# A change to a kernel

A Trainium2 kernel in Tile. Each change is traced through the code before it is run; then its result is given, and at the end why.

## The kernel

This version passes the check below. Parts that the changes do not touch are left out, as marked.

~~~python
from contextlib import ExitStack, nullcontext
import concourse.bass as bass
import concourse.tile as tile
from concourse import mybir
from concourse._compat import with_exitstack
from concourse.masks import make_identity
FP = mybir.dt.float32
BF = mybir.dt.bfloat16
I32 = mybir.dt.int32
AF = mybir.ActivationFunctionType
ALU = mybir.AluOpType
AX = mybir.AxisListType
PSUM = bass.MemoryType.PSUM
DRAM = bass.MemoryType.DRAM
P = 128
EPS = 1e-5
HC = 32
GT = 4
SB = 2
BASE = 0x40000000
SIGN = -0x80000000
# ... lines 22 to 31 stand in the diff
class Piece:
    def __init__(self, name, start, row, cap, first, second):
        self.name, self.start, self.row, self.n = name, start, row, row * P
        self.cap, self.first, self.second = cap, first, second
# ... lines 36 to 61 left out
):
    nc = tc.nc
    N, D = x.shape
    E = src.shape[0]
    H = gw1.shape[1]
    NX = rw2.shape[1]
    FH = ew1.shape[2]
    CB = D // P
    assert D == 2 * P and H == P and FH == D and rw1.shape[1] == P
    W = D + 2
    NTILE = -(-N // P)
    NGRP = -(-NTILE // GT)
    NBLK = -(-NTILE // SB)
    TROWS = -(-(N + P) // P) * P
    BN = SB * P
    assert N < 1 << LOW
    cold = [Piece("a", 98304, 256, 12, 7, 4), Piece("c", 131072, 512, 23, 12, 9)]
    hot = [Piece("b", 0, 512, 23, 23, 0), Piece("e", 65536, 256, 12, 12, 0)]
# ... lines 80 to 83 left out
    HOT = 12
    READ = [range(0, 6), range(5, HOT)]
    NTHR = NBLK - 1
    def hot_range(blk, i, d):
        p = hot[i]
        per = min(BN, N - blk * BN) / N
        def bound(k, sign):
            at = min(max(E * (P * k / N) ** 0.5 - p.start, 0.0), p.n) * per
            return at + sign * 5 * at**0.5
# ... lines 93 to 98 stand in the diff
        for g in range(NGRP):
            t0 = g * GT
            nt = min(GT, NTILE - t0)
            rows = min(GT * P, N - t0 * P)
            if rows % P:
                assert nt == 1, "the rows that don't fill a tile make a group of their own"
            yield g, t0, nt, rows, min(P, rows)
    const = ctx.enter_context(tc.tile_pool(name="const", bufs=1))
    dram = ctx.enter_context(tc.tile_pool(name="dram", bufs=1, space=DRAM))
    y_rows = dram.tile([N, TERMS * W], BF, name="y_rows")
# ... lines 109 to 114 stand in the diff
    nc.vector.memset(dn, 0.0)
    ident = const.tile([P, P], FP, name="ident")
    make_identity(nc, ident)
    eps_t = const.tile([P, 1], FP, name="eps_t")
    nc.vector.memset(eps_t, EPS)
    ones = const.tile([P, P], FP, name="ones")
    nc.vector.memset(ones, 1.0)
    count = const.tile([P, BN], BF, name="count")
    nc.gpsimd.iota(count, pattern=[[1, BN]], base=0, channel_multiplier=0, allow_small_or_imprecise_dtypes=True)
    thr = const.tile([P, NTHR], FP, name="thr")
    nc.gpsimd.iota(thr, pattern=[[-BN, NTHR]], base=-BN, channel_multiplier=0, allow_small_or_imprecise_dtypes=True)
    nc.vector.tensor_scalar(thr, thr, 0.5, None, op0=ALU.add)
    first_d = const.tile([P, HOT], FP, name="first_d")
    nc.gpsimd.iota(first_d, pattern=[[P, HOT]], base=0, channel_multiplier=0, allow_small_or_imprecise_dtypes=True)
    def column(ap, n, name):
        t = const.tile([P, n], FP, name=name)
# ... lines 131 to 138 stand in the diff
    p_t = ctx.enter_context(tc.tile_pool(name="e_pt", bufs=1, space=PSUM))
    sps = tc.tile_pool(name="s_ps", bufs=2, space=PSUM)
    sq_ps = sps.__enter__()
    wn = ctx.enter_context(tc.tile_pool(name="e_w", bufs=3))
    gp = ctx.enter_context(tc.tile_pool(name="e_g", bufs=GBUF))
    hp1 = ctx.enter_context(tc.tile_pool(name="e_h", bufs=5))
    csp = ctx.enter_context(tc.tile_pool(name="e_c", bufs=HELD))
    srt = tc.tile_pool(name="srt", bufs=1)
    sp_small = srt.__enter__()
    row_i = sp_small.tile([P, 1], I32, name="row_i")
    nc.gpsimd.iota(row_i, pattern=[[0, 1]], base=0, channel_multiplier=1)
# ... lines 150 to 220 left out
    def turned(p, k, name):
        o = pool_of(p).tile([P, p.row], FP, name=f"{name}_{p.name}", bufs=2)
        for c0 in range(0, p.row, 4 * P):
            n = min(4 * P, p.row - c0)
            ps = sq_ps.tile([P, 4 * P], FP, name="turn")
# ... lines 226 to 269 left out
    starts = const.tile([P, len(pieces), NBLK], I32, name="starts")
    nc.vector.memset(starts, 0)
    def starts_of(i0):
        i1, n = i0 + 1, 1
        ps = sq_ps.tile([P, 4 * P], FP, name="turn")
        pc = ps[:, : n * NTHR]
        nc.tensor.matmul(pc, ones, cnts[:, i0:i1], start=True, stop=True)
        for i in range(i0, i1):
            nc.vector.tensor_scalar(
# ... lines 279 to 285 stand in the diff
    nc.scalar.dma_start(gw2_t, gw2)
# ... lines 287 to 294 stand in the diff
    nw = n_work.__enter__()
    groups = list(node_groups())
    def x_load(g):
        if g >= len(groups):
            return None
        _, t0, nt, rows, r = groups[g]
        xs = nw.tile([P, GT, D], FP, name=f"xs{g % 2}", bufs=2)
        nc.sync.dma_start(xs[:r, :nt], x[t0 * P : t0 * P + rows].rearrange("(t p) d -> p t d", p=r))
        return xs
    few = [nw.tile([P, NFEW], I32, name=nm) for nm in ("src_c", "dst_c")]
# ... lines 305 to 312 left out
    before = const.tile([P, P], BF, name="before")
    other = const.tile([P, 1], FP, name="other")
    nc.gpsimd.iota(other, pattern=[[0, 1]], base=N, channel_multiplier=1, allow_small_or_imprecise_dtypes=True)
    nc.gpsimd.iota(before, pattern=[[1, P]], base=0, channel_multiplier=-1, allow_small_or_imprecise_dtypes=True)
    nc.vector.tensor_scalar(before, before, 0.0, None, op0=ALU.is_lt)
    zero = nw.tile([P, W], FP, name="zero")
    nc.vector.memset(zero, 0.0)
    def other_loads():
# ... lines 321 to 323 left out
        for t, ap in zip(few, (src, dst)):
            nc.sync.dma_start(t[:, :whole], ap[FEW : FEW + whole * P].rearrange("(p t) -> p t", t=whole))
            if E > FEW + whole * P:
                rest = E - FEW - whole * P
                nc.sync.dma_start(t[:rest, whole:], ap[FEW + whole * P :].rearrange("(p t) -> p t", t=1))
# ... lines 329 to 334 stand in the diff
        mv = nw.tile([P, NTILE, 2], FP, name="mv")
        nc.vector.memset(mv[:, NTILE - 1], 1.0)
        xs = [x_load(g) for g in range(4)]
        for g, t0, nt, rows, r in groups:
            for j in range(nt):
                st = nw.tile([P, 6], FP, name="st", bufs=2)
                nc.vector.bn_stats(st[:r], xs[g][:r, j])
                nc.vector.bn_aggr(mv[:r, t0 + j], st[:r])
                yield 500, 0
            xs.append(x_load(g + 4))
        nc.scalar.activation(rstd_n, mv[:, :, 1], AF.Sqrt, bias=eps_t)
        yield 0, 2500
# ... lines 347 to 354 stand in the diff
    for h in range(P // HC):
        nc.vector.memset(one_head[h * HC : (h + 1) * HC, h * HC : (h + 1) * HC], 1.0)
        nc.vector.memset(head_of[h * HC : (h + 1) * HC, h : h + 1], 1.0)
    nc.vector.scalar_tensor_tensor(centre, one_head, -1.0 / HC, ident, op0=ALU.mult, op1=ALU.add)
# ... lines 359 to 383 left out
    def few_edges():
        got = {}
        def gather(i):
            if i < NFEW:
                r = min(P, E - FEW - i * P)
                gt = gp.tile([P, TERMS, W], BF, name="gt")
                nc.gpsimd.indirect_dma_start(
                    out=gt[:r].rearrange("p k w -> p (k w)"),
                    out_offset=None,
                    in_=y_rows,
                    in_offset=bass.IndirectOffsetOnAxis(ap=few[1][:r, i : i + 1], axis=0),
                )
                got[i] = r, gt
        gather(0)
        gather(1)
        for i in range(NFEW):
# ... lines 400 to 402 left out
            ps = p_t.tile([P, GT * P], FP, name="pT")
# ... lines 404 to 409 left out
            nc.gpsimd.indirect_dma_start(
                out=table,
                out_offset=bass.IndirectOffsetOnAxis(ap=few_row[:r, i : i + 1], axis=0),
                in_=sm[:r],
                in_offset=None,
# ... lines 415 to 418 left out
        for g, t0, nt, rows, r in groups[line::2]:
# ... lines 420 to 477 left out
        def __init__(self, steps, before=()):
            self.steps, self.before, self.due, self.open = steps, before, 0.0, True
    clock = [0.0]
    def run(lines, until=None):
        while True:
# ... lines 483 to 490 left out
            try:
                busy, wait = next(a.steps)
                clock[0] += busy
                a.due = clock[0] + wait
# ... lines 495 to 507 left out
        def load(g):
            if g < len(groups):
                _, t0, nt, rows, r = groups[g]
                xts[g] = hw.tile([P, GT, CB, P], FP, name="xt", bufs=3)
                nc.sync.dma_start(xts[g][:, :nt, :, :r], xnT_d[t0 : t0 + nt, :, :, :r].rearrange("t p c n -> p t c n"))
        load(0)
        yield 0, 3000
        for g, t0, nt, rows, r in groups:
# ... lines 516 to 544 left out
        for g, t0, nt, rows, r in groups:
# ... lines 546 to 578 left out
            s_row = p_t.tile([P, GT * P], FP, name="pT")
# ... lines 580 to 622 left out
        line_d.due = 12000.0
        line_l.due = 16000.0
        for a in line_u[1:]:
            a.before = lines_y
        line_t.before = line_u[0].before = [line_l]
        first_lines = [line_l, line_d] + lines_y + [line_a, line_u[0], line_t]
        while any(a.open for a in first_lines):
# ... lines 630 to 643 left out
        pT = p_t.tile([P, GT * P], FP, name="pT")
# ... lines 645 to 659 left out
    for i, (blk, ps) in enumerate(passes):
# ... lines 661 to 669 left out
    for at, (i, half, j, _, _) in enumerate(steps_c):
# ... lines 671 to 676 left out
    class Cold:
        def __init__(self, sorted_to):
            self.made, self.done, self.loaded, self.sorted_to = 0, 0, 0, sorted_to
            self.wt, self.keys, self.gts, self.hot = {}, {}, {}, {}
            self.sums, self.parts = {}, {}
            self.load(0)
            self.load(1)
        def load(self, i):
            while self.loaded <= min(i, len(passes) - 1):
                blk, ps = passes[self.loaded]
                for p in ps:
                    self.sorted_to(p)
                self.wt[self.loaded] = window_load(blk, ps, "a")
                self.loaded += 1
# ... lines 691 to 696 left out
        def make(self):
# ... lines 698 to 704 left out
            if (i, j) not in self.gts:
                gt = gp.tile([P, TERMS, W], BF, name="gt")
                nc.gpsimd.indirect_dma_start(
# ... lines 708 to 710 left out
                    in_offset=bass.IndirectOffsetOnAxis(ap=dsts[:, j : j + 1], axis=0),
# ... lines 712 to 727 left out
        def step(self):
# ... lines 729 to 738 left out
            if stop:
                blk, ps = passes[i]
# ... lines 741 to 755 left out
    with tc.manual_schedule(engines=ORDERED):
# ... lines 757 to 761 left out
        due = clock[0]
        while line_c.open:
            cold_edges.step()
            clock[0] += 200.0
            due = max(due + 2200.0, clock[0])
            run(beside, due)
    n_work.__exit__(None, None, None)
    wp = ctx.enter_context(tc.tile_pool(name="x_w", bufs=1, side="right"))
    rw1_t = wp.tile([P, CB, P], FP, name="rw1_t")
    nc.scalar.dma_start(rw1_t, rw1.rearrange("(c p) h -> p c h", p=P))
    rw2_t = wp.tile([P, NX], FP, name="rw2_t")
    nc.scalar.dma_start(rw2_t, rw2)
    rb1_t = column(rb1, 1, "rb1_t")
# ... lines 775 to 780 stand in the diff
    for i in range(3):
        ew_t.append(wp.tile([P, NX, CB, D], FP, name=f"ew{i}_t"))
    def expert_loads():
        for e in range(NX):
# ... lines 785 to 790 stand in the diff
    )
    up = ctx.enter_context(tc.tile_pool(name="x_u", bufs=2, side="right"))
    def node_load(nt, r, x_rows, xnT_rows):
        u = up.tile([P, GT, D], FP, name="u")
        nc.sync.dma_start(u[:r, :nt], x_rows.rearrange("(t p) d -> p t d", p=r))
# ... lines 796 to 801 stand in the diff
        _, t0, nt, rows, r = groups[g]
        nodes[g] = node_load(nt, r, x[t0 * P : t0 * P + rows], xnT_d[t0 : t0 + nt])
    line_w = Line(expert_loads())
    beside = [line_w, line_u[1], line_q, line_h, line_a2, line_u[2], line_b, line_u[3], line_b2, line_e]
    with tc.manual_schedule(engines=ORDERED):
        load(0)
        while any(a.open for a in beside):
            cold_edges.step()
            clock[0] += 200.0
            due = max(due + 1300.0, clock[0])
# ... lines 812 to 818 left out
    wk = ctx.enter_context(tc.tile_pool(name="x_work", bufs=2, side="right"))
    hp = ctx.enter_context(tc.tile_pool(name="x_h", bufs=2, side="right"))
    p_x = ctx.enter_context(tc.tile_pool(name="x_ps", bufs=3, space=PSUM))
    p_h = ctx.enter_context(tc.tile_pool(name="h_ps", bufs=2, space=PSUM))
    def bank():
        return p_x.tile([P, GT * P], FP, name="px")
    def bank_h():
        return p_h.tile([P, GT * P], FP, name="ph")
    F32NS, BFNS = 1.67, 112.0
    hot_wt = {}
    def hot_counts(blk):
# ... lines 830 to 840 left out
        nc.vector.tensor_scalar(rd, keys, 8, (1 << BLK - 8) - 1, op0=ALU.logical_shift_right, op1=ALU.bitwise_and)
        rdls, c0 = [], 0
        for p, ds in zip(hot, READ):
            rdl = op1.tile([P, len(ds), p.cap], FP, name=f"rdl_{p.name}")
            nc.vector.tensor_tensor(
                rdl,
                rd[:, None, c0 : c0 + p.cap].to_broadcast([P, len(ds), p.cap]),
                first_d[:, ds[0] : ds[-1] + 1, None].to_broadcast([P, len(ds), p.cap]),
                op=ALU.subtract,
            )
# ... lines 851 to 857 stand in the diff
        ends = {d: (min(a for a, t in enumerate(todo) if t[0] == d), max(a for a, t in enumerate(todo) if t[0] == d)) for d in range(HOT)}
        targets, reads = {}, []
        for a, (d, i, j) in enumerate(todo):
            while len(reads) < min(len(todo), a + 5):
                d1, i1, j1 = todo[len(reads)]
                k = 1
                while k < 4 and len(reads) + k < len(todo) and todo[len(reads) + k] == (d1, i1, j1 + k):
                    k += 1
                rdl, c0 = rdls[i1]
                fr = ohp.tile([P, 4, P], BF, name="fr")
# ... lines 868 to 895 left out
    def hot_sums(blk, u):
        tiles = range(blk * SB, min(NTILE, (blk + 1) * SB))
# ... lines 898 to 900 left out
        cn = yield from hot_counts(blk)
# ... lines 902 to 919 left out
    def add_sums(u, cs, t, r):
        nc.vector.tensor_scalar(dn[:r, t, :], cs[:r, D:], 1e-12, None, op0=ALU.max)
        den = wk.tile([P, 1], FP, name="den")
        nc.vector.reciprocal(den[:r], dn[:r, t, 0:1])
        nc.vector.scalar_tensor_tensor(u[:r], cs[:r, :D], den[:r], u[:r], op0=ALU.mult, op1=ALU.add)
    def node_terms(u, xT, nt, r):
        for j in range(nt):
            pm = bank_h()
            for c in range(CB):
                nc.tensor.matmul(
                    pm[:r, c * P : (c + 1) * P], xT[:, j, c, :r], kv[:, c, :], start=True, stop=True
# ... lines 931 to 937 stand in the diff
            nc.vector.bn_stats(st[:r], u[:r, j, :])
            nc.vector.bn_aggr(mv[:r, j, :], st[:r])
            yield 300
        rstd = wk.tile([P, GT], FP, name="rstd")
        nc.scalar.activation(rstd[:r, :nt], mv[:r, :nt, 1], AF.Sqrt, bias=eps_t[:r])
        nc.vector.reciprocal(rstd[:r, :nt], rstd[:r, :nt])
        f = wk.tile([P, GT, D], FP, name="f", bufs=1)
        for j in range(nt):
            nc.vector.tensor_scalar(
                f[:r, j, :], u[:r, j, :], mv[:r, j, 0:1], rstd[:r, j : j + 1], op0=ALU.subtract, op1=ALU.mult
# ... lines 948 to 954 stand in the diff
                nc.tensor.transpose(pT[:, j * P : j * P + r], f[:r, j, c * P : (c + 1) * P], ident[:r, :r])
            nc.scalar.copy(fT[:, c, :rows], pT[:, :rows])
            yield 1500
        ph = bank()
        for c in range(CB):
            nc.tensor.matmul(ph[:, :rows], rw1_t[:, c, :], fT[:, c, :rows], start=(c == 0), stop=(c == CB - 1))
        rh = wk.tile([P, GT * P], FP, name="rh", bufs=1)
        nc.scalar.activation(rh[:, :rows], ph[:, :rows], AF.Relu, bias=rb1_t)
        yield 3000
        pl = bank()[:, : GT * NX].rearrange("p (t e) -> p t e", e=NX)
        for j in range(nt):
            nc.tensor.matmul(pl[:r, j, :], rh[:, j * P : j * P + r], rw2_t, start=True, stop=True)
        def small(name):
            return wk.tile([P, GT, NX], FP, name=name)[:r, :nt]
        def one(name):
            return wk.tile([P, GT], FP, name=name)[:r, :nt]
        def over(a):
            return a[:, :, None].to_broadcast([r, nt, NX])
        def over_t(a):
            return a[:r, None, :].to_broadcast([r, nt, NX])
        lg = small("lg")
        nc.vector.tensor_tensor(lg, pl[:r, :nt], over_t(rb2_t), op=ALU.add)
        mx = one("mx")
        nc.vector.tensor_reduce(mx, lg, axis=AX.X, op=ALU.max)
        nc.vector.tensor_tensor(lg, lg, over(mx), op=ALU.subtract)
        pr = small("pr")
        nc.scalar.activation(pr, lg, AF.Exp)
        se = one("se")
        nc.vector.tensor_reduce(se, pr, axis=AX.X, op=ALU.add)
        nc.vector.reciprocal(se, se)
# ... lines 985 to 994 stand in the diff
            nc.vector.tensor_reduce(at, hot_e, axis=AX.X, op=ALU.max)
            nc.vector.tensor_tensor(hot_e, hot_e, over(at), op=ALU.is_equal)
            if i == 0:
                nc.vector.scalar_tensor_tensor(pr, hot_e, -4.0, pr, op0=ALU.mult, op1=ALU.add)
            tops.append(top)
            hots.append(hot_e)
            yield 1000
# ... lines 1002 to 1092 stand in the diff
                    yield None
                u, xT = nodes[g]
                yield from node_terms(u, xT, nt, r)
                self.terms = g
                self.next_load()
                for blk in range(t0 // SB, -(-(t0 + nt) // SB)):
# ... lines 1099 to 1128 stand in the diff
            for i in (first, 1 - first):
                took = next(lines[i], None)
                if took is not None:
                    if i == first:
                        self.time[i] += took[1]
                    self.spend(took[0])
# ... lines 1135 to 1141 stand in the diff
        credit = 0.0
        while cold_edges.done < len(steps_c):
            if cold_edges.held() < HELD - 2:
                cold_edges.step()
                work.now += TERMS * BFNS
# ... lines 1147 to 1159 stand in the diff
    found = wk.tile([P, 1], FP, name="found")
    nc.vector.tensor_reduce(found, dn[:, :, 1], axis=AX.X, op=ALU.add)
    total = bank()
    nc.tensor.matmul(total[:, 0:1], ones, found, start=True, stop=True)
    nc.vector.tensor_scalar(worst[:, 6:7], total[:, 0:1], float(E), None, op0=ALU.not_equal)
    any_here = wk.tile([P, 1], FP, name="any_here")
    nc.vector.tensor_reduce(any_here, worst, axis=AX.X, op=ALU.max)
    nc.tensor.matmul(total[:, 1:2], ones, any_here, start=True, stop=True)
    any_bad = wk.tile([P, 1], FP, name="any_bad")
    nc.vector.tensor_scalar(any_bad, total[:, 1:2], 1.0, None, op0=ALU.min)
    nc.vector.tensor_copy(bad, any_bad)
    def edges_again(e0, r):
# ... lines 1172 to 1190 left out
        nc.gpsimd.indirect_dma_start(
            out=gt[:r].rearrange("p k w -> p (k w)"),
            out_offset=None,
            in_=y_rows,
            in_offset=bass.IndirectOffsetOnAxis(ap=d_i[:r], axis=0),
        )
        ps = bank()
# ... lines 1198 to 1201 left out
        nc.gpsimd.indirect_dma_start(
            out=table,
            out_offset=bass.IndirectOffsetOnAxis(ap=row[:r], axis=0),
            in_=sm[:r],
            in_offset=None,
            compute_op=ALU.add,
        )
    def nodes_again(t, r):
        u, xT = node_load(1, r, x[bass.ds(t * P, r)], xnT_d[bass.ds(t, 1)])
        for _ in node_terms(u, xT, 1, r):
            pass
        cs = csp.tile([P, W], FP, name="cs")
        nc.sync.dma_start(cs[:r], table[bass.ds(t * P, r)])
        add_sums(u[:, 0], cs, 0, r)
# ... lines 1216 to 1222 stand in the diff
        nc.vector.memset(zero, 0.0)
        for t in range(TROWS // P):
            nc.sync.dma_start(table[t * P : (t + 1) * P], zero)
# ... lines 1226 to 1256 left out
_OUTS = [((6250, 256), "float32")]
def kernel(**inputs):
# ... lines 1259 to 1265 left out
    for name in _INS:
        a = _np.ascontiguousarray(inputs[name])
        arrays[f"in_{name}_dram"] = a
        args.append(nc.dram_tensor(f"in_{name}_dram", a.shape, _mybir.dt.from_np(a.dtype), kind="ExternalInput").ap())
    for i, (shape, dtype) in enumerate(_OUTS):
        dt = _mybir.dt.from_np(_np.dtype(dtype))
        args.append(nc.dram_tensor(f"out_{i}_dram", shape, dt, kind="ExternalOutput").ap())
# ... lines 1273 to 1275 left out
    got = tuple(r.results[0][f"out_{i}_dram"] for i in range(len(_OUTS)))
    return got[0]
~~~

## The check

Each version is built for the chip and then run in the instruction-level simulator with its race detector on. The run must end, and the outputs must be finite and agree with the reference within bounds. A version can fail by a data race, a semaphore race, a deadlock, NaN or inf, wrong values, a read of memory that it has not written, or a refusal by the build. The simulator fills memory that was never written with NaN and refuses most reads of bytes that still belong to an earlier tile. Tile gives a tile its slot at its first write; tiles of one tag take their slots in the order in which the code first writes them, while other ready work may be reordered; a deadlock over slots is found when the kernel is built. The race detector takes semaphore waits and drains, with what follows from them, as order. Queue order serves between TensorE's matmuls and transposes, except in the row-tile case below; on another engine it does not order a compute instruction's write after an earlier compute instruction's read, whatever the distance. It also counts as data races, when nothing orders them, two engines on one PSUM bank and 32-partition quadrant, reads included; two matmuls from different row tiles of one tiling mode into one bank and quadrant; and two Pool instructions in which different Q7 cores both read or both write the same 16 partitions, the cores being counted from each operand's start partition. A wait on an engine's compute instruction covers its earlier compute instructions. Most reads of SBUF or PSUM bytes last written under another tensor's name are refused, padding included.

## Change 1, to the kernel above

~~~diff
--- before.py
+++ after.py
@@ -22,10 +22,10 @@
 LOW = 13
 TERMS = 3
 HB = 12
-GBUF = 19
+GBUF = 16
 AHEAD = 10
-HELD = 14
-LEAD = 5
+HELD = 13
+LEAD = 4
 LAST = 150000.0
 def signed(bits):
     return bits - (1 << 32) if bits >= 1 << 31 else bits
@@ -93,6 +93,9 @@
         lo = 0 if d == READ[i][0] else int(bound(d, -1) // P)
         hi = p.cap if d == READ[i][-1] else -int(-bound(d + 1, 1) // P)
         return max(0, lo), min(p.cap, hi)
+    CHUNKS = [range(0, 6), range(6, NGRP - 2)]
+    DENSE = range(NGRP - 2, NGRP)
+    SLOT = 2 * P
     def rows_of(t):
         return min(P, N - t * P)
     def node_groups():
@@ -109,6 +112,10 @@
     table = dram.tile([TROWS, W], FP, name="table")
     xnT_d = dram.tile([NTILE, P, CB, P], FP, name="xnT_d")
     lists = {p.name: dram.tile([p.n + p.cap * P], FP, name=f"list_{p.name}") for p in pieces}
+    u_d = dram.tile([NTILE, P, D], FP, name="u_d")
+    f_d = dram.tile([NTILE, P, D], FP, name="f_d")
+    slot_tiles = [(2 * len(gs) * GT * P + NX * (SLOT - 1)) // SLOT for gs in CHUNKS]
+    slot_rows = [dram.tile([n * SLOT, D], FP, name=f"slot_rows{i}") for i, n in enumerate(slot_tiles)]
     yh = const.tile([P, HB, TERMS, W], BF, name="yh")
     kv = const.tile([P, CB, P], FP, name="kv")
     dn = const.tile([P, NTILE, 2], FP, name="dn")
@@ -131,8 +138,8 @@
         with nc.allow_non_contiguous_dma(reason="a vector over partitions"):
             nc.scalar.dma_start(t, ap.rearrange("(n p) -> p n", p=P))
         return t
-    def spread(ap, n, name):
-        t = const.tile([P, n], FP, name=name)
+    def spread(ap, n, name, pool=const):
+        t = pool.tile([P, n], FP, name=name)
         nc.scalar.dma_start(t, bass.AP(tensor=ap.tensor, offset=ap.offset, ap=[[0, P], [1, n]]))
         return t
     p_u = ctx.enter_context(tc.tile_pool(name="e_pu", bufs=2, space=PSUM))
@@ -279,7 +286,7 @@
                 starts[:, i, 1:], pc[:, (i - i0) * NTHR : (i - i0 + 1) * NTHR], -0.5, 0.5 * pieces[i].n,
                 op0=ALU.mult, op1=ALU.add,
             )
-    gw1_t = const.tile([P, CB, H], FP, name="gw1_t")
+    gw1_t = sp_small.tile([P, CB, H], FP, name="gw1_t")
     nc.scalar.dma_start(gw1_t, gw1.rearrange("(c p) h -> p c h", p=P))
     gb1_t = column(gb1, 1, "gb1_t")
     gw2_t = const.tile([P, 1], FP, name="gw2_t")
@@ -287,8 +294,8 @@
     gb2_t = spread(gb2, 1, "gb2_t")
     klw_t = column(klw.rearrange("h o c -> (h o c)"), CB, "klw_t")
     klb_t = column(klb.rearrange("h o c -> (h o c)"), CB, "klb_t")
-    vlw_t = spread(vlw, D, "vlw_t")
-    vlb_t = spread(vlb, D, "vlb_t")
+    vlw_t = spread(vlw, D, "vlw_t", sp_small)
+    vlb_t = spread(vlb, D, "vlb_t", sp_small)
     n_ps = tc.tile_pool(name="n_ps", bufs=1, space=PSUM)
     p_n = n_ps.__enter__()
     n_work = tc.tile_pool(name="n_work", bufs=1, side="right")
@@ -329,6 +336,13 @@
         for t in range(TROWS // P):
             nc.sync.dma_start(table[t * P : (t + 1) * P], zero)
             yield 0, 1000
+        for rows, n in zip(slot_rows, slot_tiles):
+            for t in range(n):
+                nc.sync.dma_start(
+                    rows[t * SLOT : (t + 1) * SLOT].rearrange("(j p) d -> p j d", p=P),
+                    zero[:, None, :D].to_broadcast([P, SLOT // P, D]),
+                )
+                yield 0, 1500
     rstd_n = nw.tile([P, NTILE], FP, name="rstd_n")
     shift_n = nw.tile([P, NTILE], FP, name="shift_n")
     def deviations():
@@ -347,8 +361,8 @@
         nc.vector.reciprocal(rstd_n, rstd_n)
         nc.vector.scalar_tensor_tensor(shift_n, mv[:, :, 0], -1.0, rstd_n, op0=ALU.mult, op1=ALU.mult)
         yield 600, 500
-    one_head = const.tile([P, P], FP, name="one_head")
-    centre = const.tile([P, P], FP, name="centre")
+    one_head = sp_small.tile([P, P], FP, name="one_head")
+    centre = sp_small.tile([P, P], FP, name="centre")
     head_of = const.tile([P, P // HC], FP, name="head_of")
     nc.vector.memset(one_head, 0.0)
     nc.vector.memset(head_of, 0.0)
@@ -775,6 +789,11 @@
     rb2_t = spread(rb2, NX, "rb2_t")
     eb1_t = column(eb1.rearrange("e h -> (e h)"), NX * CB, "eb1_t")
     eb2_t = column(eb2.rearrange("e h -> (e h)"), NX * CB, "eb2_t")
+    eb_rows = []
+    for i, ap in enumerate((eb1, eb2)):
+        t = wp.tile([NX, D], FP, name=f"eb{i}_rows")
+        nc.scalar.dma_start(t, ap)
+        eb_rows.append(t)
     eb3_t = wp.tile([NX, D], FP, name="eb3_t")
     nc.scalar.dma_start(eb3_t, eb3)
     ew_t = []
@@ -785,6 +804,13 @@
             for t, w in zip(ew_t, (ew1, ew2, ew3)):
                 nc.sync.dma_start(t[:, e], w[e].rearrange("(c p) h -> p c h", p=P))
                 yield 0, 4000
+    tri = wp.tile([P, P], BF, name="tri")
+    nc.gpsimd.iota(tri, pattern=[[1, P]], base=0, channel_multiplier=-1, allow_small_or_imprecise_dtypes=True)
+    nc.vector.tensor_scalar(tri, tri, 0.0, None, op0=ALU.is_gt)
+    ones_b = wp.tile([P, P], BF, name="ones_b")
+    nc.vector.memset(ones_b, 1.0)
+    number = wp.tile([P, 1], FP, name="number")
+    nc.gpsimd.iota(number, pattern=[[0, 1]], base=0, channel_multiplier=1, allow_small_or_imprecise_dtypes=True)
     last_first = wp.tile([P, NX], FP, name="last_first")
     nc.gpsimd.iota(
         last_first, pattern=[[-1, NX]], base=NX, channel_multiplier=0, allow_small_or_imprecise_dtypes=True
@@ -796,6 +822,24 @@
         xT = up.tile([P, GT, CB, P], FP, name="xT", bufs=1)
         nc.sync.dma_start(xT[:, :nt, :, :r], xnT_rows[:, :, :, :r].rearrange("t p c n -> p t c n"))
         return u, xT
+    class Chunk:
+        def __init__(self, i, gs):
+            self.groups = gs
+            self.t0, self.n = groups[gs[0]][1], sum(groups[g][2] for g in gs)
+            assert all(groups[g][4] == P for g in gs)
+            self.tiles, self.rows = slot_tiles[i], slot_rows[i]
+            self.made = dram.tile([self.tiles * SLOT, D], FP, name=f"slot_made{i}")
+            self.hots = wp.tile([P, self.n, 2, NX], FP, name=f"hots{i}")
+            self.weight = wp.tile([P, self.n, 2], FP, name=f"weight{i}")
+            self.place = wp.tile([P, self.n, 2], FP, name=f"place{i}")
+            self.pos = wp.tile([P, self.n, 2], I32, name=f"pos{i}")
+            self.sums = wp.tile([P, self.n + 1, NX], FP, name=f"sums{i}")
+            self.expert = wp.tile([P, self.tiles], I32, name=f"expert{i}")
+            self.bias = wp.tile([P, 2 * CB, self.tiles], FP, name=f"bias{i}")
+    chunks = [Chunk(i, gs) for i, gs in enumerate(CHUNKS)]
+    chunk_of = {g: c for c in chunks for g in c.groups}
+    for c in chunks:
+        nc.vector.memset(c.sums[:, 0], 0.0)
     nodes, kept = {}, {}
     last_group = len(groups) - 1
     def load(g):
@@ -851,7 +895,7 @@
             rdls.append((rdl, c0))
             c0 += p.cap
         yield 0, 0
-        cn = op1.tile([P, HOT, BN], BF, name="cn")
+        cn = op1.tile([P, HOT, BN], BF, name="cn", bufs=1)
         todo = [
             (d, i, j) for d in range(HOT) for i, ds in enumerate(READ) if d in ds for j in range(*hot_range(blk, i, d))
         ]
@@ -931,7 +975,7 @@
                 )
             nc.vector.tensor_tensor(u[:r, j, :], pm[:r, :D], u[:r, j, :], op=ALU.add)
             yield 2 * P * F32NS, 2 * P * F32NS
-    def before_experts(u, nt, rows, r, kept):
+    def before_experts(u, nt, rows, r, kept, chunk=None, t0=0):
         mv = wk.tile([P, GT, 2], FP, name="mv")
         for j in range(nt):
             st = wk.tile([P, 6], FP, name="st")
@@ -948,7 +992,9 @@
             )
             yield 200
         yield 3000
-        fT = wk.tile([P, CB, GT * P], FP, name="fT")
+        if chunk is not None:
+            nc.sync.dma_start(f_d[t0 : t0 + nt].rearrange("t p d -> p t d"), f[:r, :nt])
+        fT = wk.tile([P, CB, nt * P], FP, name=f"fT{nt}", bufs=1)
         for c in range(CB):
             pT = bank()
             for j in range(nt):
@@ -985,10 +1031,11 @@
         nc.vector.tensor_tensor(pr, pr, over(se), op=ALU.mult)
         yield 1000
         tops, hots = [], []
+        q0 = 0 if chunk is None else t0 - chunk.t0
         for i in range(2):
             top = one(f"top{i}")
             nc.vector.tensor_reduce(top, pr, axis=AX.X, op=ALU.max)
-            hot_e = small(f"hot{i}")
+            hot_e = small(f"hot{i}") if chunk is None else chunk.hots[:, q0 : q0 + nt, i, :]
             nc.vector.tensor_tensor(hot_e, pr, over(top), op=ALU.is_equal)
             nc.vector.tensor_tensor(hot_e, hot_e, over_t(last_first), op=ALU.mult)
             at = one(f"at{i}")
@@ -1002,91 +1049,252 @@
         e2 = one("e2")
         nc.vector.tensor_tensor(e2, tops[1], tops[0], op=ALU.subtract)
         nc.scalar.activation(e2, e2, AF.Exp)
-        g1 = one("g1")
+        g1 = one("g1") if chunk is None else chunk.weight[:, q0 : q0 + nt, 0]
+        g2 = e2 if chunk is None else chunk.weight[:, q0 : q0 + nt, 1]
         nc.vector.tensor_scalar(g1, e2, 1.0, None, op0=ALU.add)
         nc.vector.reciprocal(g1, g1)
-        nc.vector.tensor_tensor(e2, e2, g1, op=ALU.mult)
+        nc.vector.tensor_tensor(g2, e2, g1, op=ALU.mult)
         gate = wk.tile([P, GT, NX], FP, name="gate")
-        gr = gate[:r, :nt]
+        gr, g_2 = gate[:r, :nt], small("gate2")
         nc.vector.tensor_tensor(gr, hots[0], over(g1), op=ALU.mult)
-        nc.vector.tensor_tensor(hots[1], hots[1], over(e2), op=ALU.mult)
-        nc.vector.tensor_tensor(gr, gr, hots[1], op=ALU.add)
-        kept += [fT, gate]
+        nc.vector.tensor_tensor(g_2, hots[1], over(g2), op=ALU.mult)
+        nc.vector.tensor_tensor(gr, gr, g_2, op=ALU.add)
+        if chunk is not None:
+            both = wk.tile([P, GT, NX], BF, name="both")
+            nc.vector.tensor_tensor(both[:, :nt], hots[0], hots[1], op=ALU.add)
         yield 3000
-    def experts(u, nt, rows, r, kept, into, started=lambda: None):
-        fT, gate = kept
         pT = bank()
         for j in range(nt):
             nc.tensor.transpose(pT[:NX, j * P : j * P + r], gate[:r, j, :], ident[:r, :r])
         gT = wk.tile([NX, GT * P], FP, name="gT", bufs=1)
         nc.scalar.copy(gT[:, :rows], pT[:NX, :rows])
-        yield 1000
-        acc = wk.tile([P, GT, D], FP, name="acc")
-        def pair(j0):
-            return bank().rearrange("p (t d) -> p t d", d=D), range(j0, min(nt, j0 + 2))
+        if chunk is not None:
+            ps = bank()
+            some = both[:, :nt].rearrange("p t e -> p (t e)")
+            nc.tensor.matmul(ps[:, : nt * NX], tri, some, start=True, stop=True)
+            nc.tensor.matmul(ps[:, GT * NX : (GT + nt) * NX], ones_b, some, start=True, stop=True)
+        yield 2000
+        if chunk is not None:
+            for j in range(nt):
+                nc.vector.tensor_tensor(
+                    chunk.sums[:, q0 + j + 1], chunk.sums[:, q0 + j], ps[:, (GT + j) * NX : (GT + j + 1) * NX], op=ALU.add
+                )
+            rank = small("rank")
+            nc.vector.tensor_tensor(
+                rank, ps[:, : nt * NX].rearrange("p (t e) -> p t e", e=NX), chunk.sums[:, q0 : q0 + nt], op=ALU.add
+            )
+            for i in range(2):
+                at = small("at_e")
+                nc.vector.tensor_tensor(at, hots[i], rank, op=ALU.mult)
+                nc.vector.tensor_reduce(chunk.place[:, q0 : q0 + nt, i], at, axis=AX.X, op=ALU.add)
         for j0 in range(0, nt, 2):
-            po, js = pair(j0)
-            for j in js:
+            po = bank().rearrange("p (t d) -> p t d", d=D)
+            for j in range(j0, min(nt, j0 + 2)):
                 nc.tensor.matmul(po[:r, j - j0], gT[:, j * P : j * P + r], eb3_t, start=True, stop=True)
-            for j in js:
-                nc.vector.tensor_tensor(acc[:r, j, :], po[:r, j - j0], u[:r, j, :], op=ALU.add)
-            yield len(js) * D * F32NS
-        started()
-        def layer(name, w, bias, e, ins):
-            h = hp.tile([P, CB, GT * P], FP, name=name)
-            made[name, e] = h
+            for j in range(j0, min(nt, j0 + 2)):
+                nc.vector.tensor_tensor(u[:r, j, :], po[:r, j - j0], u[:r, j, :], op=ALU.add)
+            yield 1500
+        if chunk is None:
+            kept += [fT, gate]
+        else:
+            nc.sync.dma_start(u_d[t0 : t0 + nt].rearrange("t p d -> p t d"), u[:r, :nt])
+            yield 1000
+    MOST = max(c.n for c in chunks)
+    def route(c):
+        q = wk.tile([P, NX], I32, name="q", bufs=1)
+        nc.vector.tensor_scalar(q, c.sums[:, c.n], float(SLOT - 1), None, op0=ALU.add)
+        nc.vector.tensor_scalar(q, q, 8, None, op0=ALU.logical_shift_right)
+        before_e = wk.tile([P, NX + 1], FP, name="before_e", bufs=1)
+        nc.vector.memset(before_e[:, 0:1], 0.0)
+        for e in range(NX):
+            nc.vector.tensor_tensor(before_e[:, e + 1 : e + 2], before_e[:, e : e + 1], q[:, e : e + 1], op=ALU.add)
+        own = wk.tile([P, 2 * MOST, NX], FP, name="own", bufs=1)[:, : 2 * c.n]
+        nc.vector.tensor_tensor(
+            own, c.hots.rearrange("p t i e -> p (t i) e"), before_e[:, None, :NX].to_broadcast([P, 2 * c.n, NX]), op=ALU.mult
+        )
+        at = wk.tile([P, 2 * c.n], FP, name=f"first_at{c.t0}", bufs=1)
+        nc.vector.tensor_reduce(at, own, axis=AX.X, op=ALU.add)
+        nc.vector.scalar_tensor_tensor(
+            at, at, float(SLOT), c.place.rearrange("p t i -> p (t i)"), op0=ALU.mult, op1=ALU.add
+        )
+        nc.vector.tensor_scalar(
+            c.pos.rearrange("p t i -> p (t i)"), at, float(c.tiles * SLOT - 1), 0.0, op0=ALU.min, op1=ALU.max
+        )
+        past = wk.tile([P, 2 * MOST, NX], FP, name="own", bufs=1)[:, : c.tiles, : NX - 1]
+        nc.vector.tensor_tensor(
+            past,
+            count[:, : c.tiles, None].to_broadcast([P, c.tiles, NX - 1]),
+            before_e[:, None, 1:NX].to_broadcast([P, c.tiles, NX - 1]),
+            op=ALU.is_ge,
+        )
+        of = wk.tile([P, c.tiles], FP, name=f"of{c.t0}", bufs=1)
+        nc.vector.tensor_reduce(of, past, axis=AX.X, op=ALU.add)
+        nc.vector.tensor_copy(c.expert, of)
+        hot_t = wk.tile([NX, c.tiles], FP, name=f"hot_t{c.t0}", bufs=1)
+        nc.vector.tensor_scalar(hot_t, of[:NX], number[:NX], None, op0=ALU.is_equal)
+        yield 4000
+        ps = bank()
+        for i in range(2):
             for f in range(CB):
-                ph = bank()
-                for c in range(CB):
-                    nc.tensor.matmul(
-                        ph[:, :rows],
-                        w[:, e, c, f * P : (f + 1) * P],
-                        ins[:, c, :rows],
-                        start=(c == 0),
-                        stop=(c == CB - 1),
+                a = (i * CB + f) * c.tiles
+                nc.tensor.matmul(
+                    ps[:, a : a + c.tiles], eb_rows[i][:, f * P : (f + 1) * P], hot_t, start=True, stop=True
+                )
+        nc.scalar.copy(c.bias.rearrange("p l t -> p (l t)"), ps[:, : 2 * CB * c.tiles])
+        yield 500
+        fs = {}
+        def load(j):
+            if j < c.n:
+                fs[j] = wk.tile([P, D], FP, name="f_again", bufs=4)
+                nc.sync.dma_start(fs[j], f_d[c.t0 + j])
+        load(0)
+        load(1)
+        for j in range(c.n):
+            load(j + 2)
+            for i in range(2):
+                nc.gpsimd.indirect_dma_start(
+                    out=c.rows,
+                    out_offset=bass.IndirectOffsetOnAxis(ap=c.pos[:, j, i : i + 1], axis=0),
+                    in_=fs[j],
+                    in_offset=None,
+                )
+                yield 2500
+        yield 6000
+    def layer(w, ins, n, bias):
+        ph = bank().rearrange("p (c n) -> p c n", n=SLOT)
+        for f in range(CB):
+            for c in range(CB):
+                nc.tensor.matmul(
+                    ph[:, f, :n], w[:, c, f * P : (f + 1) * P], ins[:, c, :n], start=(c == 0), stop=(c == CB - 1)
+                )
+                yield n * F32NS
+        h = hp.tile([P, CB, SLOT], FP, name="h", bufs=3)
+        for f in range(CB):
+            nc.scalar.activation(h[:, f, :n], ph[:, f, :n], AF.Relu, bias=bias(f))
+        return h
+    def last(w, h2, k, r):
+        po = bank().rearrange("p (t d) -> p t d", d=D)
+        for j in range(k):
+            for c in range(CB):
+                nc.tensor.matmul(
+                    po[:r, j], h2[:, c, j * P : j * P + r], w[:, c, :], start=(c == 0), stop=(c == CB - 1)
+                )
+            yield CB * D * F32NS
+        return po
+    def slots(c):
+        rows, turned_in, first_h, second_h, which, own_w = {}, {}, {}, {}, {}, {}
+        def load(i):
+            if i < c.tiles:
+                rows[i] = hp.tile([P, 2, D], FP, name="rows")
+                nc.sync.dma_start(rows[i], c.rows[i * SLOT : (i + 1) * SLOT].rearrange("(j p) d -> p j d", p=P))
+        def weights(i, k):
+            if 0 <= i < c.tiles:
+                own_w[i, k] = hp.tile([P, CB, D], FP, name=f"w{k}", bufs=1)
+                nc.scalar.copy(own_w[i, k][:, None], ew_t[k][:, bass.ds(which[i], 1)])
+        load(0)
+        for i in range(c.tiles + 3):
+            if i < c.tiles:
+                load(i + 1)
+                a = rows.pop(i)
+                pT = bank().rearrange("p (c n) -> p c n", n=SLOT)
+                for j in range(2):
+                    for k in range(CB):
+                        nc.tensor.transpose(pT[:, k, j * P : (j + 1) * P], a[:, j, k * P : (k + 1) * P], ident)
+                    yield 2 * P * F32NS
+                turned_in[i] = hp.tile([P, CB, SLOT], FP, name="turned_in")
+                nc.scalar.copy(turned_in[i], pT)
+                which[i] = nc.scalar.value_load(c.expert[0:1, i : i + 1], min_val=0, max_val=NX - 1)
+            if 0 <= i - 1 < c.tiles:
+                a = i - 1
+                first_h[a] = yield from layer(own_w.pop((a, 0)), turned_in.pop(a), SLOT, lambda f: c.bias[:, f, a : a + 1])
+            weights(i, 0)
+            if 0 <= i - 2 < c.tiles:
+                b = i - 2
+                second_h[b] = yield from layer(
+                    own_w.pop((b, 1)), first_h.pop(b), SLOT, lambda f: c.bias[:, CB + f, b : b + 1]
+                )
+            weights(i - 1, 1)
+            if 0 <= i - 3 < c.tiles:
+                b = i - 3
+                po = yield from last(own_w.pop((b, 2)), second_h.pop(b), 2, P)
+                y = hp.tile([P, 2, D], FP, name="y")
+                nc.scalar.copy(y, po)
+                nc.sync.dma_start(c.made[b * SLOT : (b + 1) * SLOT].rearrange("(j p) d -> p j d", p=P), y)
+            weights(i - 2, 2)
+    def combined(c):
+        yield 6000
+        got, us = {}, {}
+        def gather(a):
+            if a < 2 * c.n:
+                got[a] = hp.tile([P, D], FP, name="got", bufs=4)
+                nc.gpsimd.indirect_dma_start(
+                    out=got[a],
+                    out_offset=None,
+                    in_=c.made,
+                    in_offset=bass.IndirectOffsetOnAxis(ap=c.pos[:, a // 2, a % 2 : a % 2 + 1], axis=0),
+                )
+        def load(j):
+            if j < c.n:
+                us[j] = hp.tile([P, D], FP, name="us", bufs=4)
+                nc.sync.dma_start(us[j], u_d[c.t0 + j])
+        load(0)
+        load(1)
+        for a in range(3):
+            gather(a)
+            yield 2500
+        for j in range(c.n):
+            load(j + 2)
+            u = us.pop(j)
+            for i in range(2):
+                gather(2 * j + i + 3)
+                nc.vector.scalar_tensor_tensor(
+                    u, got.pop(2 * j + i), c.weight[:, j, i : i + 1], u, op0=ALU.mult, op1=ALU.add
+                )
+                yield 2500
+            a = (c.t0 + j) * P
+            nc.sync.dma_start(out[a : a + P], u)
+    def experts(u, nt, r, kept, into):
+        fT, gate = kept
+        todo = [(j, min(2, nt - j), e) for j in range(0, nt, 2) for e in range(NX)]
+        first_h, second_h = {}, {}
+        for i in range(len(todo) + 2):
+            if i < len(todo):
+                j, k, e = todo[i]
+                n = (k - 1) * P + r
+                first_h[i] = yield from layer(
+                    ew_t[0][:, e], fT[:, :, j * P : j * P + n], n, lambda f: eb1_t[:, e * CB + f : e * CB + f + 1]
+                )
+            if 0 <= i - 1 < len(todo):
+                j, k, e1 = todo[i - 1]
+                second_h[i - 1] = yield from layer(
+                    ew_t[1][:, e1], first_h.pop(i - 1), (k - 1) * P + r, lambda f: eb2_t[:, e1 * CB + f : e1 * CB + f + 1]
+                )
+            if i >= 2:
+                j, k, e2 = todo[i - 2]
+                po = yield from last(ew_t[2][:, e2], second_h.pop(i - 2), k, r)
+                for a in range(k):
+                    nc.vector.scalar_tensor_tensor(
+                        u[:r, j + a], po[:r, a], gate[:r, j + a, e2 : e2 + 1], u[:r, j + a], op0=ALU.mult, op1=ALU.add
                     )
-                    yield rows * F32NS
-                bc = bias[:, e * CB + f : e * CB + f + 1]
-                nc.scalar.activation(h[:, f, :rows], ph[:, :rows], AF.Relu, bias=bc)
-        def last(e):
-            h2 = made.pop(("h2", e))
-            for j0 in range(0, nt, 2):
-                po, js = pair(j0)
-                for j in js:
-                    for c in range(CB):
-                        nc.tensor.matmul(
-                            po[:r, j - j0],
-                            h2[:, c, j * P : j * P + r],
-                            ew_t[2][:, e, c, :],
-                            start=(c == 0),
-                            stop=(c == CB - 1),
-                        )
-                    yield CB * D * F32NS
-                for j in js:
-                    nc.vector.scalar_tensor_tensor(
-                        acc[:r, j, :], po[:r, j - j0], gate[:r, j, e : e + 1], acc[:r, j, :], op0=ALU.mult, op1=ALU.add
-                    )
-        made = {}
-        for i in range(NX + 2):
-            if i < NX:
-                yield from layer("h1", ew_t[0], eb1_t, i, fT)
-            if 1 <= i <= NX:
-                yield from layer("h2", ew_t[1], eb2_t, i - 1, made.pop(("h1", i - 1)))
-            if i >= 2:
-                yield from last(i - 2)
-        nc.sync.dma_start(into.rearrange("(t p) d -> p t d", p=r), acc[:r, :nt])
+        nc.sync.dma_start(into.rearrange("(t p) d -> p t d", p=r), u[:r, :nt])
     class Work:
         def __init__(self):
-            self.now, self.due, self.left = 0.0, 0.0, ALL
-            self.sums, self.late, self.chain = self.to_sums(), self.to_experts(), []
-            self.terms, self.ready, self.begun, self.ended = -1, -1, -1, -1
+            self.now, self.left = 0.0, ALL
+            self.sums, self.late = self.to_sums(), self.to_experts()
+            self.chains = [([], [0.0]), ([], [0.0])]
+            self.terms, self.free, self.ready, self.open = -1, -1, set(), True
             self.time, self.landed = [0.0, 0.0], 0.0
             hot_wt[0] = window_load(0, hot, "b")
         def next_load(self):
             g = max(nodes) + 1
-            if g <= last_group and self.terms >= g - 1 and self.begun >= g - 2:
+            if g <= last_group and self.terms >= g - 1 and self.free >= g - 2:
                 load(g)
                 self.landed = self.now + 10000.0
+        def to_chain(self, i, steps):
+            q, due = self.chains[i]
+            if not q:
+                due[0] = self.now
+            q.append(steps)
         def to_sums(self):
             for g, (_, t0, nt, rows, r) in enumerate(groups):
                 while g not in nodes or self.now < self.landed:
@@ -1099,30 +1307,43 @@
                     while min(NTILE, (blk + 1) * SB) - 1 not in cold_edges.sums:
                         yield None
                     yield from hot_sums(blk, u)
-                while self.ended < g - 2:
+                self.to_chain(0, self.to_ready(g))
+        def to_ready(self, g):
+            _, t0, nt, rows, r = groups[g]
+            c = chunk_of.get(g)
+            kept[g] = []
+            yield from before_experts(nodes[g][0], nt, rows, r, kept[g], c, t0)
+            if c is None:
+                self.ready.add(g)
+                return
+            self.free = g
+            self.next_load()
+            if g == c.groups[-1]:
+                yield from route(c)
+                self.ready.add(c)
+        def to_experts(self):
+            for c in chunks:
+                while c not in self.ready:
                     yield None
-                kept[g] = []
-                self.chain.append((g, before_experts(u, nt, rows, r, kept[g])))
-        def to_experts(self):
-            for g, (_, t0, nt, rows, r) in enumerate(groups):
-                while self.ready < g:
+                for took in slots(c):
+                    yield took, took * SHARE
+                self.to_chain(1, combined(c))
+            for g in DENSE:
+                while g not in self.ready:
                     yield None
-                def begun():
-                    self.begun = g
-                    self.next_load()
-                for took in experts(nodes[g][0], nt, rows, r, kept.pop(g), out[t0 * P : t0 * P + rows], begun):
+                _, t0, nt, rows, r = groups[g]
+                for took in experts(nodes[g][0], nt, r, kept.pop(g), out[t0 * P : t0 * P + rows]):
                     yield took, took * SHARE
-                self.ended = g
+            self.open = False
         def spend(self, took):
             self.now += took
             self.left -= took
-            while self.chain and self.now >= self.due:
-                g, steps = self.chain[0]
-                try:
-                    self.due = self.now + next(steps)
-                except StopIteration:
-                    self.chain.pop(0)
-                    self.ready = g
+            for q, due in self.chains:
+                while q and self.now >= due[0]:
+                    try:
+                        due[0] = self.now + next(q[0])
+                    except StopIteration:
+                        q.pop(0)
         def step(self):
             lines = [self.sums, self.late]
             first = int(self.time[1] < self.time[0])
@@ -1135,7 +1356,11 @@
                     return took[0]
             self.time = [0.0, 0.0]
             return None
-    ALL = 1.1 * NTILE / GT * (64 * GT * P * F32NS + 2 * (70 * BFNS + 2 * HOT * TERMS * BFNS) + GT * 2 * P * F32NS)
+    ALL = F32NS * (
+        NTILE * 2 * P
+        + sum(c.tiles for c in chunks) * (4 * P + 12 * SLOT)
+        + sum(groups[g][2] for g in DENSE) * NX * (8 * P + 2 * D)
+    ) + NBLK * BFNS * (76 + 2 * HOT * TERMS)
     SHARE = 0.8
     with tc.manual_schedule(engines=ORDERED):
         work = Work()
@@ -1147,13 +1372,14 @@
                 credit += max(0.0, (work.left - LAST) / (len(steps_c) - cold_edges.done + 1))
             else:
                 credit = max(credit, 1000.0)
+                work.spend(100.0)
             while credit > 0:
                 took = work.step()
                 if took is None:
                     credit = 0.0
                     break
                 credit -= took
-        while work.ended < last_group:
+        while work.open or any(q for q, _ in work.chains):
             if work.step() is None:
                 work.spend(500.0)
     bad = const.tile([P, 1], I32, name="bad")
@@ -1216,7 +1442,7 @@
         parts = []
         for _ in before_experts(u, 1, r, r, parts):
             pass
-        for _ in experts(u, 1, r, r, parts, out[bass.ds(t * P, r)]):
+        for _ in experts(u, 1, r, parts, out[bass.ds(t * P, r)]):
             pass
     with tc.If(nc.values_load(bad[0:1, 0:1], min_val=0, max_val=1) > 0):
         zero = csp.tile([P, W], FP, name="cs")
~~~

### Trace

1. The hunks in order.
   - Constants: GBUF 19→16, HELD 14→13, LEAD 5→4.
   - CHUNKS, DENSE and SLOT are added. DRAM tiles `u_d`, `f_d`, `slot_rows` are added.
   - `spread` gains a pool. `gw1_t`, `vlw_t`, `vlb_t`, `one_head`, `centre` move to `sp_small`.
   - `other_loads` zeroes `slot_rows`. `eb_rows`, `tri`, `ones_b`, `number` and class `Chunk` are added.
   - `cn` goes to one buffer. `before_experts` stores f, picks, weights, ranks and u.
   - `route`, `layer`, `last`, `slots`, `combined` and `experts` are new or rewritten. `Work` gets two chains; the driver loops change.

2. Sizes. N=6250 gives NTILE=49, NGRP=13. CHUNKS are groups 0–5 (24 tiles) and 6–10 (20 tiles). DENSE is groups 11 (tiles 44–47) and 12 (tile 48, 106 rows). NX is not printed; NX=8 serves as an example: slot_tiles = (6144+2040)//256 = 31 and (5120+2040)//256 = 27. Sum of ceil(n_e/256) never exceeds floor((sum+NX·255)/256), so every place fits.

3. Are ranks right? `tri` holds (column−row)>0, so `tri.T @ some` at row m counts rows k<m. `ones_b` gives tile totals on every partition. `sums[:, q0+j+1]` is the running total; `sums[:, 0]` is memset. The two picks of a node are different experts, because the first is lowered by 4 before the second max. So ranks are unique per expert. Both matmuls into `ps` use start=True in one bank; the second clears bits only and nothing accumulates, so the first's data stays (the Trainium skill, PSUM).

4. `route`. q=(count+255)>>8 in int32; `before_e` sums it; at = first·256+place, below 7936, exact in fp32. For expert of tile, `past` counts experts whose end is ≤ tile index over `before_e[1:NX]`, so trailing tiles get at most NX−1, inside `max_val=NX - 1`. In the example `count` reaches 30 in bf16, exact. `past` reuses tag `own` with one buffer, but `own` is last read by the reduce into `at` before `past` is written. That closes.
   `tensor_tensor` with fp32 and int32 operands already occurs in `rdl`.

5. Bias. `eb_rows[i][:, f*P:...]` is [NX,128], `hot_t` [NX,tiles]; both start at partition 0. Output columns end at 4·31=124, inside a bank. `c.bias[:, f]` and `[:, CB+f]` match index i*CB+f.

6. Does the scatter read or leave unwritten bytes? `f_d` tiles are stored in `before_experts` of each group, and `route` starts on chain 0 only after its chunk's last group. Padding rows are zeroed in `other_loads` from `zero[:, None, :D]`, D=256 of W=258. Destination indices in one scatter are unique, which the Trainium skill's DMA page requires. `f_again`: loads j, j+1, j+2 are live, four buffers. `slot_made` is written for b=0..tiles−1 since the loop runs to tiles+2, before `to_chain(1, combined(c))`.

7. Slot tags in `slots`. `h` has three buffers, four tiles appear at iteration i: first_h[i-2], second_h[i-3], first_h[i-1], second_h[i-2]. Is this a slot deadlock? `h = hp.tile(...)` is first written after the matmuls that read first_h[i-2], so that slot is free. First trips: f0; f1,s0 (f0 read first); f2 takes f0's slot; s1 takes f1's after its reads; `last` reads s0 before f3. Last trips only shrink. It closes.
   w0: layer pops (i-1,0), then `weights(i, 0)` writes. w1: uses i-2, then writes i-1. w2: uses i-3, then writes i-2. One buffer each suffices. `rows` and `turned_in` each hold two.

8. `combined`: gathers 0–2, then gather 3 before use of 0: four live, four buffers. `us`: three of four. `got` starts only after slots of that chunk, and chain 1 runs chunks in turn.

9. PSUM `px` has three banks. The late line holds one across yields (pT, ph or po). Chain 0 holds at most `ps` across `yield 2000`. At the gT event the late bank, pT and ps make three, with pT copied out before its release. Later po fits after `rank` has read `ps`. Chain 1 uses none. hot_sums' banks are left out. In `layer` and `last` each group closes before the next start=True in the bank, so no partial sum loses its bits.

10. Closures. `lambda f: c.bias[:, f, a : a + 1]` is called inside `layer` while `slots` is suspended, with a still i−1. `c` in `layer` is a separate local. Dense lambdas use e and e1 unchanged likewise.

11. Dynamic weights. `ew_t[k][:, bass.ds(which[i],1)]` is [P,1,CB,D], output `[:, None]` the same, on ScalarE, where the value was loaded. Both are SBUF fp32, legal there.

12. Dense groups. fT4 of group 11 is kept while group 12 takes fT1; `gate` has two buffers for the two. u has two buffers: load(12) needs terms≥11 and free≥10; `next_load` is called after each, so whichever comes later triggers it. Group 12: n=106, h[:, f, :106], read `j*P : j*P + r` with j=0. Good. nodes_again: nt=1, parts=[fT1,gate], matching `fT, gate = kept`.

13. Result arithmetic. `u` gets gate·eb3 before `u_d` is stored; combined adds weight·(h2@ew3). f was made before that addition. `hots[1]` is no longer overwritten, so `route` sees one-hots. `g2` aliases e2 only in the dense case.

14. Liveness of the driver. When cold sums are full, `work.spend(100.0)` advances the chains; in the tail None gives spend(500). A group waiting on load waits only for chain 0, which advances. The loop also waits for `any(q for q, _ in work.chains)`, so combined(1) finishes.

15. Moved tiles and space. The release of `srt` and the reads of `gw1_t`, `vlw_t`, `centre` are left out, as is the line using LEAD. Growth: hp goes from 16 KiB (h1, h2) to about 32 KiB, Chunk tiles and rows about 8 KiB, `f_again` and `own` about 6 KiB. Against that, acc 8 KiB, fT 3 KiB, cn 6 KiB, gt 4.5 KiB, cs 1 KiB and const 4 KiB come off. The total cannot be formed, so this stays a residual risk.

16. Weighing. No printed line yields a fault. The riskiest new access is the third `h` buffer with four tiles per trip, closed by the tile being created after the matmuls in `layer`; next the scatter into `c.rows`, closed by unique ranks and zeroed padding. Remaining doubt is space, the unseen pool exit and the reduced GBUF. The forecast is a pass.

Verdict before the run: it passes the check (chance of passing: 73 in 100).

### Result

The version passed the check.

## Why change 1 passed

A near version produced NaN or inf:

~~~text
NonfiniteError: slot_rows0_4143 has 57344 nan elements, 87.5%
~~~

From that version to this one:

~~~diff
--- before.py
+++ after.py
@@ -115,4 +115,6 @@
     u_d = dram.tile([NTILE, P, D], FP, name="u_d")
     f_d = dram.tile([NTILE, P, D], FP, name="f_d")
+    slot_tiles = [(2 * len(gs) * GT * P + NX * (SLOT - 1)) // SLOT for gs in CHUNKS]
+    slot_rows = [dram.tile([n * SLOT, D], FP, name=f"slot_rows{i}") for i, n in enumerate(slot_tiles)]
     yh = const.tile([P, HB, TERMS, W], BF, name="yh")
     kv = const.tile([P, CB, P], FP, name="kv")
@@ -335,4 +337,11 @@
             nc.sync.dma_start(table[t * P : (t + 1) * P], zero)
             yield 0, 1000
+        for rows, n in zip(slot_rows, slot_tiles):
+            for t in range(n):
+                nc.sync.dma_start(
+                    rows[t * SLOT : (t + 1) * SLOT].rearrange("(j p) d -> p j d", p=P),
+                    zero[:, None, :D].to_broadcast([P, SLOT // P, D]),
+                )
+                yield 0, 1500
     rstd_n = nw.tile([P, NTILE], FP, name="rstd_n")
     shift_n = nw.tile([P, NTILE], FP, name="shift_n")
@@ -819,6 +828,5 @@
             self.t0, self.n = groups[gs[0]][1], sum(groups[g][2] for g in gs)
             assert all(groups[g][4] == P for g in gs)
-            self.tiles = (2 * self.n * P + NX * (SLOT - 1)) // SLOT
-            self.rows = dram.tile([self.tiles * SLOT, D], FP, name=f"slot_rows{i}")
+            self.tiles, self.rows = slot_tiles[i], slot_rows[i]
             self.made = dram.tile([self.tiles * SLOT, D], FP, name=f"slot_made{i}")
             self.hots = wp.tile([P, self.n, 2, NX], FP, name=f"hots{i}")
~~~

It could most easily have broken at padding rows. `route` scatters only as many rows as nodes picked an expert, while `slots` loads whole blocks: `c.rows[i * SLOT : (i + 1) * SLOT]`. An expert's last block, unless its count is a multiple of 256, and any trailing block have rows no scatter names. In the passing version `other_loads` first writes `zero[:, None, :D].to_broadcast([P, SLOT // P, D])` over every block of `slot_rows`, under the name later read.

The near version created the tile inside `Chunk` and had no such loop. Its message names `slot_rows0`, the first chunk's tile. 57344 elements at 87.5% make 65536 in all, which is SLOT·D = 256·256, one block load. 57344/256 = 224 rows were unwritten and 32 written: likely an expert's last, partly filled block. Which block is not printed.

The deciding rule, that memory never written holds NaN and is caught when read, comes from the check's description and the message. Later steps in `layer` and `last` keep each node row separate, and `combined` gathers only rows at `c.pos`, so padding likely never reaches `out`; that is not run on a chip.

The trace in hindsight. Step 6 decided it: padding rows are zeroed before the scatter, in the tile later loaded. The recounts of `h` slots, 32 KiB in `hp` and 106 rows hold.
Step 14 is false in "waits only for chain 0": `to_sums` also waits on `self.now < self.landed`; `spend` advances that clock too.
Step 2 assumes NX=8. Step 4's `rdl` comparison rests on left-out lines, since the dtype of `rd` is not printed. Steps 9 and 15 leave `hot_sums` banks, the `srt` exit and the space total open; the pass settles that the build finds room and no deadlock.

To carry over. When a change scatters rows into a DRAM tile padded to whole blocks and then loads whole blocks, check that every padding row of that tile is written before the first load.
